# A change to a kernel

A Trainium2 kernel in Tile. Each change is traced through the code before it is run; then its result is given, and at the end why.

## The kernel

This version passes the check below. Parts that the changes do not touch are left out, as marked.

~~~python
import math
from contextlib import ExitStack
import concourse.bass as bass
import concourse.tile as tile
from concourse import mybir
from concourse.bass import ds
from concourse.masks import make_identity
from concourse._compat import with_exitstack
F32 = mybir.dt.float32
I32 = mybir.dt.int32
I16 = mybir.dt.int16
U8 = mybir.dt.uint8
BF16 = mybir.dt.bfloat16
AF = mybir.ActivationFunctionType
OP = mybir.AluOpType
AX = mybir.AxisListType
ENG = mybir.EngineType
PSUM = bass.MemoryType.PSUM
P = 128
S = 64
V = 32
V3 = 3 * V
D = S + V3
TB = 5
BG = 25
EG = BG * TB * P
BT = 3
EB = BT * P
W = 16
Q = 4
SB = 4 * BT
SIDE = SB
AHEAD = 5 * SB
NF = 4
MARGIN = 128
NO = 16
NWT = 224
NPR = 2 * S + 3 * V3
ROWS = 4 * W
ROW = 4 * D
OFF_FIRST = 63
OFF_EVERY = 54
OFF_LEAD = 51
OFF_MARGIN = 2
LOT = 32
RAWS = 20
RAW_FIRST = 24
RAW_EVERY = 30
RAW_STEPS = [RAW_FIRST + RAW_EVERY * r for r in range(RAWS)]
RAW_TILES = (0, 1, 3, 4)
RAW_TILE0 = Q * RAW_FIRST
CYC = [(i, (i + 1) % 3, (i + 2) % 3) for i in range(3)]
PIECE = {k: n for n, k in enumerate(
# ... lines 54 to 76 left out
):
    nc = tc.nc
    N = x.shape[0]
    NT = attr.shape[1]
    NP = NT * P
    G = src.shape[0]
    GT = src.shape[2]
    TT = G * GT
    NB = -(-TT // BT)
    RATE = round(N / NB)
    assert NP >= N - 1 + W
    consts = ctx.enter_context(tc.tile_pool(name="consts", bufs=1))
    dram = ctx.enter_context(tc.tile_pool(name="dram", bufs=1, space=bass.MemoryType.DRAM))
    h_tab = dram.tile([N, D], F32, name="h_tab")
    NG = -(-NB // NO)
    bounds = dram.tile([1, NG * NO], I32, name="bounds")
    raw_tab = dram.tile([RAWS, P, Q * D], F32, name="raw_tab")
    of_tile = dram.tile([1, NB * BT], I32, name="of_tile")
    least = dram.tile([1, 1], I32, name="least")
# ... lines 96 to 98 left out
    rel = consts.tile([P, TT], I16, name="rel")
    rows = consts.tile([NG, NO], I32, name="rows")
    early = consts.tile([1, 1], F32, name="early")
    zero = consts.tile([P, 1], F32, name="zero")
    nc.vector.memset(zero, 0.0)
    ones = consts.tile([1, P], F32, name="ones")
    nc.vector.memset(ones, 1.0)
    again = consts.tile([1, 1], I32, name="again")
    redo = consts.tile([1, 1], I32, name="redo")
    loads = ctx.enter_context(tc.tile_pool(name="loads", bufs=2))
    ends = ctx.enter_context(ExitStack())
    ends_pool = ends.enter_context(tc.tile_pool(name="ends", bufs=1))
    def quads(halves):
        out = []
        for t in range(0, max(halves), 2):
            out.append([(half, u) for half in range(2) for u in range(t, t + 2) if u < halves[half]])
        return out
    CT = 2 * SIDE
    chunks = [(c, (SIDE, SIDE)) for c in range(0, TT - CT + 1, CT)]
    left = len(chunks) * CT
    if left < TT:
        assert BT <= TT - left < 2 * BT
        chunks.append((left, (BT, TT - left - BT)))
    def tile_of(c, half, u):
        return chunks[c][0] + u // BT * 2 * BT + half * BT + u % BT
    steps = []
    for c, (_, halves) in enumerate(chunks):
        for i, slots in enumerate(quads(halves)):
            steps.append((c, i, [(tile_of(c, half, u), half, u) for half, u in slots]))
    slot_of = {}
    for _, _, tiles in steps:
        for t, _, _ in tiles:
            slot_of[t] = len(slot_of)
    aheads = {}
    def ahead(t):
        a0 = t // AHEAD * AHEAD
        if a0 not in aheads:
            n = min(AHEAD, TT - a0)
            idx = loads.tile([P, AHEAD], I32, name="idx")
            eat = loads.tile([P, AHEAD, 4], F32, name="eat")
            k = 0
            while k < n:
                g, u = divmod(a0 + k, GT)
                m = min(n - k, GT - u)
# ... lines 143 to 148 left out
    def index(t):
        a0, idx, _ = ahead(t)
        return idx[:, t - a0:t - a0 + 1]
    def by_slots(out, of, n, f):
        m = n // SB
        for u in range(2 * BT if m else 0):
            o, i = out[:, u // 2 * Q + u % 2:u // 2 * Q + u % 2 + 1], of[:, u // BT * 2 * BT + u % BT:][:, :1]
            f(bass.AP(tensor=o.tensor, offset=o.offset,
                      ap=[o.ap[0], [SB * o.ap[1][0], m], [2 * o.ap[1][0], 2], *o.ap[2:]]),
              bass.AP(tensor=i.tensor, offset=i.offset,
                      ap=[i.ap[0], [SB * i.ap[1][0], m], [BT * i.ap[1][0], 2], *i.ap[2:]]),
              u // BT * 2, m)
        return m * SB
    ess = {}
    def load_chunk(c, queue=nc.sync):
        if c in ess:
            return
        t0, halves = chunks[c]
        es = ess[c] = loads.tile([2 * S, SIDE * P], F32, name="es")
        for half, n in enumerate(halves):
            to = es[half * S:(half + 1) * S]
            e0 = (t0 + half * BT) * P
            if n < BT:
                queue.dma_start(to[:, :n * P], es_t[:, e0:e0 + n * P])
# ... lines 173 to 179 left out
    ident = consts.tile([P, P], F32, name="ident")
    make_identity(nc, ident)
    iota_i = consts.tile([P, P], I32, name="iota_i")
    nc.gpsimd.iota(iota_i, pattern=[[1, P]], base=0, channel_multiplier=0)
    eps = consts.tile([P, 1], F32, name="eps")
    nc.vector.memset(eps, 1e-5)
    assert all(T % 6 == 0 for T in RAW_STEPS)
    raw_of = {T: r for r, T in enumerate(RAW_STEPS)}
    raw_cols = consts.tile([P, RAWS, 5], I32, name="raw_cols")
    lo_of = consts.tile([P, RAWS, 5], I32, name="lo_of")
    hi_of = consts.tile([P, RAWS, 5], I32, name="hi_of")
    iota_p = consts.tile([P, P], F32, name="iota_p")
    l1v = consts.tile([V3, V3], F32, name="l1v")
    nc.vector.memset(l1v, 0.0)
    def load_raw_columns(a, b):
        for r in range(a, b):
            t = steps[RAW_STEPS[r]][2][0][0]
            assert [u for u, _, _ in steps[RAW_STEPS[r]][2]] == [t + k for k in RAW_TILES]
            assert divmod(t, GT) == (r, RAW_TILE0 - 5 * r) and t + 5 <= (r + 1) * GT
        of = src[a][:, RAW_TILE0 - 5 * a:][:, :5]
        nc.sync.dma_start(raw_cols[:, a:b],
                          bass.AP(tensor=of.tensor, offset=of.offset,
                                  ap=[of.ap[0], [P * GT - 5, b - a], [1, 5]]))
    w1 = consts.tile([2 * S, 2 * S], F32, name="w1")
    nc.vector.memset(w1, 0.0)
    w2 = consts.tile([2 * S, NWT], F32, name="w2")
    l2 = consts.tile([P, 11, V3], F32, name="l2")
    nc.vector.memset(l2, 0.0)
    share = ends_pool.tile([1, NB], I32, name="share")
    nc.gpsimd.iota(share, pattern=[[RATE, NB]], base=0, channel_multiplier=0)
    row0 = ends_pool.tile([1, TT], I32, name="row0")
    bases_row = ends_pool.tile([1, NB], I32, name="bases_row")
    def load_bases():
        nc.vector.tensor_copy(bases_row, row0[:, :(NB - 1) * BT + 1:BT])
        nc.sync.dma_start(bounds[:, :NB], bases_row)
        even = NB // NO
        nc.sync.dma_start(rows[:even], bounds[0, :even * NO].rearrange("(g k) -> g k", k=NO))
        if even < NG:
            nc.sync.dma_start(rows[even:, :NB - even * NO], bounds[:, even * NO:NB])
    U = 4
    dt = ends_pool.tile([P, TT], I32, name="dt")
    lo = ends_pool.tile([P, NB], F32, name="lo")
    CH = 4 * U * P
    starts = list(range(0, N, CH))
    with tc.tile_pool(name="nodes", bufs=len(starts)) as nodes, tc.tile_pool(
        name="nodes_ps", bufs=6, space=PSUM
    ) as nps, tc.tile_pool(name="z_ps", bufs=2, space=PSUM) as zps:
        loaded = []
        def times(n, w):
            return bass.AP(tensor=w.tensor, offset=w.offset, ap=[[0, n], *w.ap])
        def load(c0):
            cn = min(CH, N - c0)
            quarters = 4 if cn == CH else 1
            assert quarters == 4 or cn <= U * P
            xa = nodes.tile([P, CH], F32, name="xa")
            nc.sync.dma_start(xa[:S, :cn], xs_t[:, c0:c0 + cn])
            nc.sync.dma_start(xa[S:, :cn], xv_t[:2 * V, c0:c0 + cn])
            xz = nodes.tile([P, U * P], F32, name="xz")
# ... lines 238 to 243 left out
        def load_maps():
            raw = ends_pool.tile([2 * S, NWT], F32, name="raw")
            for half in range(2):
                r = slice(half * S, (half + 1) * S)
                nc.sync.dma_start(w1[r, r], fc_w1)
            nc.sync.dma_start(raw, times(2, fc_w2))
            return raw
        def bases():
            base_f = ends_pool.tile([1, NB], F32, name="base_f")
            nc.vector.tensor_copy(base_f, bases_row)
            for b0 in range(0, NB, U * P):
                b1 = min(NB, b0 + U * P)
                ps = nps.tile([P, U, P], F32, name="hp").rearrange("p u c -> p (u c)")
                nc.tensor.matmul(ps[:, :b1 - b0], ones, base_f[:, b0:b1], start=True, stop=True)
                nc.scalar.copy(lo[:, b0:b1], ps[:, :b1 - b0])
            nc.vector.tensor_sub(share, bases_row, share)
            nc.vector.tensor_reduce(early, share, AX.X, OP.min)
            nc.vector.tensor_scalar(early, early, -float(MARGIN), None, op0=OP.is_lt)
        load_raw_columns(0, 4)
        at = consts.tile([P, NT], F32, name="at")
        nc.scalar.dma_start(at, attr)
        l1 = consts.tile([P, P], F32, name="l1")
        nc.vector.memset(l1, 0.0)
        l1z = consts.tile([P, P], F32, name="l1z")
        nc.vector.memset(l1z, 0.0)
        nc.scalar.dma_start(l1[:S, :S], lin1_ws)
        wv4 = ends_pool.tile([P, V], F32, name="wv4")
# ... lines 271 to 277 left out
        ath = consts.tile([P, NT], F32, name="ath")
# ... lines 279 to 289 left out
        def scale():
            for m, of, by in scales:
                nc.vector.tensor_scalar_mul(m, of, by)
            scales.clear()
        def gather_raw(r):
            rg = nodes.tile([P, Q, D], F32, name="raw_rows", bufs=10)
            for t, k in enumerate(RAW_TILES):
                nc.gpsimd.indirect_dma_start(
                    out=rg[:, t, :], out_offset=None, in_=x,
                    in_offset=bass.IndirectOffsetOnAxis(ap=raw_cols[:, r, k:k + 1], axis=0))
            nc.scalar.dma_start(raw_tab[r], rg.rearrange("p t d -> p (t d)"))
        raws = list(range(RAWS))
        for k, c0 in enumerate(starts):
# ... lines 303 to 306 left out
            ht = nodes.tile([P, 4 * U, D], F32, name="ht", bufs=3)
            nt = -(-cn // P)
            first = c0 // P
            full = cn // P
            for t0 in range(0, nt, U):
                ps = nps.tile([P, U, P], F32, name="hp")
                for t in range(t0, min(t0 + U, nt)):
                    n = min(P, cn - t * P)
                    nc.tensor.matmul(ps[:n, t - t0], xa[:, t * P:t * P + n], l1,
                                     start=True, stop=True)
                k = min(U, full - t0)
                nc.vector.tensor_mul(
                    ht[:, t0:t0 + k, :P], ps[:, :k],
                    at[:, first + t0:first + t0 + k, None].to_broadcast([P, k, P]))
                if t0 + k < nt <= t0 + U:
                    n = cn - full * P
                    nc.vector.tensor_scalar(ht[:n, full, :P], ps[:n, full - t0],
                                            at[:n, first + full:first + full + 1], None, op0=OP.mult)
            pz = zps.tile([P, U, 4, V], F32, name="pz")
# ... lines 326 to 344 left out
            if cn > full * P:
                nc.scalar.dma_start(h_tab[c0 + full * P:c0 + cn, :], ht[:n, full])
            for _ in range(3 if c0 < starts[-1] else len(raws)):
                gather_raw(raws.pop(0))
    for i in range(3):
# ... lines 350 to 360 left out
    scs = consts.tile([S, V3], F32, name="scs")
    nc.sync.dma_start(scs, sc_ws)
    scales.append((scs, scs, 1.0 / math.sqrt(S)))
    scv = consts.tile([V3, V3], F32, name="scv")
    nc.vector.memset(scv, 0.0)
    wv3 = ends_pool.tile([V3, V], F32, name="wv3")
# ... lines 367 to 372 left out
    for w, name in ((lin2_ws, "w2s"), (lin2_wv, "w2v")):
        n = w.shape[0] // V
        of_l2[name] = ends_pool.tile([P, n, w.shape[1]], F32, name=name)
        for a in range(4):
# ... lines 377 to 388 left out
    for to, part, pieces, w, r0, c0, by in maps:
        for k, piece in enumerate(pieces):
            four, at_p = divmod(PIECE[piece], 4)
            m = terms.setdefault((to, part, four), len(terms))
            at_r = at_p * V
            r = l2[at_r:at_r + V, m, c0:c0 + w.shape[1]]
            of = of_l2["w2s" if w is lin2_ws else "w2v"]
            scales.append((r, of[at_r:at_r + V, r0 // V + k], by))
    assert len(terms) == 11
    def relative(out, of, b0, m):
        l = lo[:, b0:b0 + 1]
        nc.vector.tensor_tensor(
            out, of, bass.AP(tensor=l.tensor, offset=l.offset,
                             ap=[l.ap[0], [4 * l.ap[1][0], m], [l.ap[1][0], 2]]), op=OP.subtract)
# ... lines 403 to 408 left out
    sums = ctx.enter_context(tc.tile_pool(name="sums", bufs=1))
    acc = sums.tile([V3, 2, NP], F32, name="acc")
    ZP = 16
    assert NP % ZP == 0
    def clear(k):
        c = slice(k * (NP // ZP), (k + 1) * (NP // ZP))
        nc.scalar.copy(acc[:, :, c], zero[:V3, :, None].to_broadcast([V3, 2, NP // ZP]))
    def hidden(pool, psum, es, halves, t0, n):
        ph = psum.tile([2 * S, Q * P], F32, name="ph", tag="misc")
        hid = pool.tile([2 * S, Q * P], F32, name="hid")
        ends = [max(0, min(n, m - t0)) for m in halves]
        assert ends[0] >= ends[1]
        for k, c0, c1 in ((2 * S, 0, ends[1]), (S, ends[1], ends[0])):
            if c1 > c0:
                c = slice(c0 * P, c1 * P)
                nc.tensor.matmul(ph[:k, c], w1[:k, :k], es[:k, t0 * P + c0 * P:t0 * P + c1 * P],
                                 start=True, stop=True)
                nc.scalar.activation(hid[:k, c], ph[:k, c], AF.Silu, scale=1.0 / math.sqrt(64))
        return hid
    def gather(pool, idx):
        hg = pool.tile([P, Q, D], F32, name="hg")
        for t, i in enumerate(idx):
            nc.gpsimd.indirect_dma_start(
                out=hg[:, t, :], out_offset=None, in_=h_tab,
                in_offset=bass.IndirectOffsetOnAxis(ap=i, axis=0))
        return hg
    def weights(psum, hid, slots):
        pw = psum.tile([P, Q, 256], F32, name="pw")
        n = len(slots)
        for t in sorted(range(n), key=lambda t: (slots[t][1], slots[t][0])):
            half, c = slots[t]
            r = slice(half * S, (half + 1) * S)
            nc.tensor.matmul(pw[:, t, :NWT], hid[r, c * P:(c + 1) * P], w2[r],
                             start=True, stop=True)
        return pw
    def products(pool, pw, hg, n, between=None):
        pr = pool.tile([P, Q, NPR], F32, name="pr", bufs=3)
# ... lines 446 to 453 left out
            between.pop(0)()
        for k, first in enumerate(("D0", "C0", "B0")):
            first = PIECE[first] * V
            nc.vector.tensor_mul(
                pr[:, :n, first:first + V3].rearrange("p t (i c) -> p t i c", i=3),
                pw[:, :n, None, 2 * S + k * V:2 * S + (k + 1) * V].to_broadcast([P, n, 3, V]),
                hg[:, :n, S:].rearrange("p t (i c) -> p t i c", i=3))
            if between:
                between.pop(0)()
        return pr
    def select(pool, r, e):
        oh = pool.tile([P, W], F32, name="oh")
        nc.vector.tensor_tensor(oh, r.to_broadcast([P, W]), iota, op=OP.is_equal)
        sel = pool.tile([P, 1, 4, W], F32, name="sel1")
        nc.vector.tensor_mul(sel, oh[:, None, None, :].to_broadcast([P, 1, 4, W]),
                             e[:, None, :, None].to_broadcast([P, 1, 4, W]))
        return sel
    sorted_eat = {}
    def by_slot(t):
        a0, _, eat = ahead(t)
        if a0 not in sorted_eat:
            n = min(AHEAD, TT - a0)
            eas = loads.tile([P, AHEAD, 4], F32, name="eas")
            m = by_slots(eas, eat, n, lambda o, i, b0, m: nc.scalar.copy(o, i))
            for k in range(m, n):
                o = slot_of[a0 + k] - a0
                nc.scalar.copy(eas[:, o], eat[:, k])
            sorted_eat[a0] = eas
        return sorted_eat[a0]
    def one_hot(pw, tiles):
        n = len(tiles)
        t0 = slot_of[tiles[0][0]]
        oh = pw[:, :n, NWT:NWT + W]
        nc.vector.tensor_tensor(oh, rel[:, t0:t0 + n, None].to_broadcast([P, n, W]),
                                iota[:, None, :].to_broadcast([P, n, W]), op=OP.is_equal)
        return oh
    def select_quad(pool, oh, tiles, by=None):
        n = len(tiles)
        u = slot_of[tiles[0][0]] % AHEAD
        e = by_slot(tiles[0][0])[:, u:u + n]
        if by is not None:
            scaled = pool.tile([P, Q, 4], F32, name="scaled", bufs=1)
            nc.vector.tensor_mul(scaled, e, by[:, :, None].to_broadcast([P, Q, 4]))
            e = scaled
        sel = pool.tile([P, Q, 4, W], F32, name="sel", bufs=3)
        nc.vector.tensor_mul(
            sel[:, :n], oh[:, :, None, :].to_broadcast([P, n, 4, W]),
            e[:, :, :, None].to_broadcast([P, n, 4, W]))
        return sel
    def add_tile(pa, half, sel, t, pr, start, stop):
        nc.tensor.matmul(pa[half * ROWS:(half + 1) * ROWS, :NPR],
                         sel[:, t].rearrange("p k w -> p (k w)"), pr, start=start, stop=stop)
    def turned(psum, sa, tt, t3, b, n):
        pt = psum.tile([P, 512], F32, name="pt", tag="misc")
        k = n * ROWS
        for four in range(4):
            c = min(P, NPR - four * P)
            nc.tensor.transpose(pt[:c, four * P:four * P + k], sa[:k, four * P:four * P + c],
                                ident[:k, :k])
        by = pt.rearrange("c (f b k n) -> c f k b n", f=4, b=2, k=4)
        nc.scalar.copy(tt[:, :6, b:b + n].rearrange("c (f k) b n -> c f k b n", f=2),
                       by[:, :2, 1:, :n])
        nc.scalar.copy(tt[:, 6, b:b + n], by[:, 2, 0, :n])
        nc.scalar.copy(t3[:, b:b + n], by[:V, 3, 0, :n])
    def second(pool, psum, tt, t3, nb):
        po = psum.tile([V3, 2, NO, W], F32, name="po", tag="misc")
        for k, to in enumerate("sv"):
            of = [key for key in terms if key[0] == to]
            for n, (_, part, four) in enumerate(of):
                assert part and four < 2 or not part and four >= 2
                a, b = (tt[:, four * 3 + part - 1 if part else 6], P) if four < 3 else (t3, V)
                nc.tensor.matmul(po[:, k, :nb], l2[:b, terms[to, part, four]], a[:, :nb],
                                 start=(n == 0), stop=(n == len(of) - 1))
        os = pool.tile([V3, 2, NO, W], F32, name="os", bufs=1)
        nc.scalar.copy(os[:, :, :nb], po[:, :, :nb])
        return os
    def add(base, os, b):
        window = acc[:, :, ds(base, W)]
        nc.vector.tensor_add(window, window, os[:, :, b])
    def finish(fin, psum, t0, nt, p, most=NF):
        whole = nt if p == P else nt - 1
        xt = fin.tile([P, most, D], F32, name="xt", bufs=2)
        held = []
        if whole < nt:
            nc.vector.memset(xt[:, whole], 0.0)
        parts = [(slice(t0 * P, (t0 + whole) * P), slice(0, whole), P)] if whole else []
        if whole < nt:
            parts.append((slice((t0 + whole) * P, (t0 + whole) * P + p), slice(whole, nt), p))
        for nodes_of, k, n in parts:
            nc.sync.dma_start(xt[:n, k], x[nodes_of, :].rearrange("(t p) d -> p t d", p=n))
        def turn(k):
            if not held:
                held.extend(fin.tile([P, most, *shape], F32, name=name) for name, shape in (
                    ("sg", [V3]), ("y", [D]), ("st", [6]), ("mv", [2]), ("rs", [])))
            sg, y = held[:2]
            c = (t0 + k) * P
            half = ath[:, t0 + k:t0 + k + 1]
            pp = psum.tile([P, 2, V3], F32, name="pp", tag="misc")
            for m in range(2):
                nc.tensor.transpose(pp[:, m], acc[:, m, c:c + P], ident[:V3, :V3])
            nc.scalar.activation(sg[:, k], pp[:, 0], AF.Tanh, scale=half)
            nc.scalar.activation(sg[:, k], sg[:, k], AF.Identity, scale=half, bias=half)
            def rest():
                nc.vector.tensor_mul(y[:, k, :S], pp[:, 0, :S], sg[:, k, :S])
                nc.vector.tensor_mul(
                    y[:, k, S:].rearrange("p (c i) -> p i c", i=3),
                    pp[:, 1].rearrange("p (i c) -> p i c", i=3),
                    sg[:, k, None, S:].to_broadcast([P, 3, V]))
            return rest
        def residual():
            y = held[1]
            nc.vector.tensor_add(y[:, :nt], y[:, :nt], xt[:, :nt])
        def moments():
            _, y, st, mv, _ = held
            for k in range(nt):
                nc.vector.bn_stats(st[:, k], y[:, k])
            for k in range(nt):
                nc.vector.bn_aggr(mv[:, k], st[:, k])
        def root():
            mv, rs = held[3:]
            nc.scalar.activation(rs[:, :nt], mv[:, :nt, 1], AF.Sqrt, bias=eps)
        def norm():
            _, y, _, mv, rs = held
            nc.vector.reciprocal(rs[:, :nt], rs[:, :nt])
            for k in range(nt):
                nc.vector.tensor_scalar(y[:, k], y[:, k], mv[:, k, 0:1], rs[:, k:k + 1],
                                        op0=OP.subtract, op1=OP.mult)
        def store():
            y = held[1]
            for nodes_of, k, n in parts:
                nc.sync.dma_start(out[nodes_of, :].rearrange("(t p) d -> p t d", p=n), y[:n, k])
        return [lambda k=k: turn(k) for k in range(nt)] + [
            residual, moments, root, norm, lambda: None, lambda: None, store]
    tiles_of_nodes = -(-N // P)
    LAST = 2
    END = len(steps) - 5
    jobs = [(t, min(NF, tiles_of_nodes - LAST - t), P)
            for t in range(0, tiles_of_nodes - LAST, NF)]
    last_job = (tiles_of_nodes - LAST, LAST, N - (tiles_of_nodes - 1) * P)
    with tc.tile_pool(
        name="fin", bufs=1
    ) as fin, tc.tile_pool(
        name="late", bufs=2
    ) as late, tc.tile_pool(name="edge", bufs=2) as edge, tc.tile_pool(
        name="deep", bufs=4
    ) as deep, tc.tile_pool(name="off", bufs=1) as off_pool, tc.tile_pool(name="raw", bufs=1) as raw_pool, tc.tile_pool(name="pw_ps", bufs=2, space=PSUM) as pw_ps, tc.tile_pool(
        name="pa_ps", bufs=2, space=PSUM
    ) as pa_ps, tc.tile_pool(name="misc_ps", bufs=2, space=PSUM) as misc_ps:
        hids = {}
        def farthest(pool):
            far = pool.tile([P, 2], F32, name="far", bufs=1)
            def of(k, op):
                nc.vector.tensor_reduce(far[:, k:k + 1], rel, AX.X, op)
            def both():
                nc.vector.tensor_scalar(far[:, 0:1], far[:, 0:1], -float(W - 1), None, op0=OP.add)
                nc.vector.tensor_scalar(far[:, 1:2], far[:, 1:2], -1.0, None, op0=OP.mult)
                nc.vector.tensor_tensor(far[:, 0:1], far[:, 0:1], far[:, 1:2], op=OP.max)
                pf = misc_ps.tile([1, P], F32, name="pf", tag="misc")
                nc.tensor.transpose(pf, far[:, 0:1], ident)
                out = pool.tile([1, 1], F32, name="out_of", bufs=1)
                nc.vector.tensor_reduce(out, pf, AX.X, OP.max)
                nc.vector.tensor_scalar(again, out, 0.0, float(G), op0=OP.is_gt, op1=OP.mult)
                nc.vector.tensor_scalar(out, out, 0.0, None, op0=OP.is_gt)
                nc.vector.tensor_tensor(redo, early, out, op=OP.max)
            return {20: lambda: of(0, OP.max), 22: lambda: of(1, OP.min), 24: both}
        def fetch(n):
            if n + 12 < len(steps):
                for t, _, _ in steps[n + 12][2]:
                    ahead(t)
            if n + 6 < len(steps):
                c, i, _ = steps[n + 6]
                if i == 0:
                    load_chunk(c)
        class Off:
            def __init__(self):
                self.steps = list(range(OFF_FIRST, len(steps) - 12, OFF_EVERY))
                self.of = {}
                self.todo = []
                self.flat = h_tab.bitcast(U8).rearrange("n d -> (n d)")
            def begin(self, T):
                cols = loads.tile([P, Q], I32, name="cols")
                k = 0
                tiles = [t for t, _, _ in steps[T][2]]
                assert len(tiles) == Q
                while k < Q:
                    g, u = divmod(tiles[k], GT)
                    m = 1
                    while k + m < Q and tiles[k + m] == tiles[k] + m and u + m < GT:
                        m += 1
                    nc.sync.dma_start(cols[:, k:k + m], src[g][:, u:u + m])
                    k += m
                return cols
            def turn(self, cols):
                at_byte = loads.tile([P, Q], F32, name="at_byte", bufs=1)
                nc.vector.tensor_scalar(at_byte, cols, float(ROW), None, op0=OP.mult)
                pl = misc_ps.tile([Q, P], F32, name="pl", tag="misc")
                nc.tensor.transpose(pl, at_byte, ident)
                line = off_pool.tile([Q, P], I32, name="line", bufs=2)
                nc.vector.tensor_copy(line, pl)
                return line
            def fetch(self, T, line):
                hs = off_pool.tile([P, Q, D], F32, name="hs")
                self.of[T] = hs
                todo = []
                def lot(k, p0):
                    _, values = nc.values_load_multi_w_load_instructions(
                        line[k:k + 1, p0:p0 + LOT], engines=[ENG.SP], min_val=0,
                        max_val=(N - 1) * ROW, skip_runtime_bounds_check_because=
                        "every entry of src is the index of a node")
                    for j, v in enumerate(values):
                        nc.sync.dma_start(
                            hs[p0 + j:p0 + j + 1, k].bitcast(U8),
                            self.flat[ds(v, ROW)].rearrange("(o d) -> o d", o=1))
                        yield
                def every():
                    for k in range(Q):
                        for p0 in range(0, P, LOT):
                            yield from lot(k, p0)
                return every()
            def rows(self, n):
                return self.of.pop(n)
            def step(self, n):
                for T in self.steps:
                    if n == T - OFF_LEAD - 4:
                        self.cols = self.begin(T)
                    if n == T - OFF_LEAD - 1:
                        self.line = self.turn(self.cols)
                    if n == T - OFF_LEAD:
                        self.todo.append((T, self.fetch(T, self.line), [0]))
                if self.todo:
                    T, every, done = self.todo[0]
                    of = OFF_LEAD - OFF_MARGIN
                    upto = min(Q * P, -(-Q * P * (n + 1 - T + OFF_LEAD) // of))
                    while done[0] < upto:
                        next(every)
                        done[0] += 1
                    if done[0] == Q * P:
                        assert next(every, None) is None
                        self.todo.pop(0)
        turned_rows = {}
        attrs = {}
        def fetch_raw(n):
            if n + 8 in raw_of:
                T = n + 8
                rg = raw_pool.tile([P, Q, D], F32, name="rg", tag="rows", bufs=1)
                nc.sync.dma_start(rg.rearrange("p t d -> p (t d)"), raw_tab[raw_of[T]])
                attrs[T] = [rg]
        def raw_stage(T, k):
            r = raw_of[T]
            def flat():
                return raw_pool.tile([P, Q * P], F32, name="flat", bufs=2)
            def source(of, wide):
                o = of[:, r]
                return bass.AP(tensor=o.tensor, offset=o.offset,
                               ap=[o.ap[0], [3 * o.ap[1][0], 2], [o.ap[1][0], 2], [0, wide]])
            def row(wide):
                return iota_p[:, None, None, :wide].to_broadcast([P, 2, 2, wide])
            if k == 6:
                is_lo = flat()
                nc.vector.tensor_tensor(is_lo.rearrange("p (a b c) -> p a b c", a=2, b=2),
                                        row(P), source(lo_of, P), op=OP.is_equal)
                pt = misc_ps.tile([P, Q * P], F32, name="plo", tag="misc")
                for t in range(Q):
                    nc.tensor.transpose(pt[:, t * P:(t + 1) * P], is_lo[:, t * P:(t + 1) * P],
                                        ident)
                by_lo = flat()
                nc.scalar.copy(by_lo, pt)
                attrs[T].append(by_lo)
            elif k == 5:
                by_lo = attrs[T].pop()
                pat = misc_ps.tile([P, Q, P], F32, name="pat", tag="misc")
                for t in range(Q):
                    nc.tensor.matmul(pat[:, t, :NT], by_lo[:, t * P:(t + 1) * P], at,
                                     start=True, stop=True)
                is_hi = flat()[:, :Q * NT]
                nc.vector.tensor_tensor(is_hi.rearrange("p (a b c) -> p a b c", a=2, b=2),
                                        row(NT), source(hi_of, NT), op=OP.is_equal)
                is_hi = is_hi.rearrange("p (t c) -> p t c", t=Q)
                nc.vector.tensor_mul(is_hi, is_hi, pat[:, :, :NT])
                ae = raw_pool.tile([P, Q], F32, name="ae", bufs=1)
                nc.vector.tensor_reduce(ae, is_hi, AX.X, OP.add)
                attrs[T].append(ae)
            elif k in (4, 3):
# ... lines 737 to 739 left out
                pt = misc_ps.tile([P, Q * P], F32, name="prt", tag="misc")
                for t in range(Q):
                    nc.tensor.transpose(pt[:m, t * P:(t + 1) * P], rg[:, t, c], ident)
                xt = flat()
                nc.scalar.copy(xt[:m], pt[:m])
                attrs[T].append(xt)
            elif k in (2, 1):
                if k == 2:
                    turned_rows[T] = raw_pool.tile([P, Q, D], F32, name="hr", tag="rows", bufs=1)
# ... lines 749 to 751 left out
                ph = misc_ps.tile([P, Q, m], F32, name="prh", tag="misc")
# ... lines 753 to 756 left out
        def raw_stages(n):
            for k in (6, 5, 4, 3, 2, 1):
                if n + k in raw_of:
                    raw_stage(n + k, k)
        def hide(n):
            if n >= len(steps):
                return
            c, i, _ = steps[n]
            if i % 2:
                return
            load_chunk(c)
            hids[c, i // 2] = hidden(edge, misc_ps, ess[c], chunks[c][1], 2 * i, 4)
        CHN = 500
        def self_connection(c0):
            cn = min(CHN, N - c0)
            xs = loads.tile([S, CHN], F32, name="xs2", bufs=1)
            nc.sync.dma_start(xs[:, :cn], xs_t[:, c0:c0 + cn])
            xv = loads.tile([V3, CHN], F32, name="xv2", bufs=1)
            nc.sync.dma_start(xv[:, :cn], xv_t[:, c0:c0 + cn])
            def part(k, w, t):
                p = misc_ps.tile([V3, CHN], F32, name="psc", tag="misc")
                nc.tensor.matmul(p[:, :cn], w, t[:, :cn], start=True, stop=True)
                return lambda: nc.vector.tensor_add(acc[:, k, c0:c0 + cn], acc[:, k, c0:c0 + cn],
                                                    p[:, :cn])
            return [lambda: part(0, scs, xs), lambda: part(1, scv, xv)]
        pas = {}
        tts = {}
        turns = []
        maps_due, turns_due, adds = [], [], []
        def due(queue, n):
            out = []
            while queue and queue[0][0] <= n:
                out.append(queue.pop(0)[1:])
            return out
        def close(j, n):
            sa = late.tile([P, NPR], F32, name="sa")
            nc.scalar.copy(sa, pas.pop(j)[:, :NPR])
            turns_due.append((n + (2 if n < END else 1), j, sa))
        def turn_blocks(n, j, sa):
            if not turns:
                tts[0] = late.tile([P, 7, NO, W], F32, name="tt", bufs=1)
                tts[1] = late.tile([V, NO, W], F32, name="t3", bufs=1)
            turned(misc_ps, sa, tts[0], tts[1], len(turns), 2)
            turns.extend((2 * j, 2 * j + 1))
            if len(turns) == NO or NB - 2 * j - 2 in (26, 16, 6, 0):
                done = list(turns)
                turns.clear()
                maps_due.append((n + 1, done))
        def output(n, blocks):
            while adds:
                for a in add_up(adds[0][0]):
                    add(*a)
            os = second(late, misc_ps, tts[0], tts[1], len(blocks))
            at_base = {}
            run = sorted(blocks)
            while run:
                m = 1
                while m < len(run) and run[m] == run[0] + m and run[m] % NO:
                    m += 1
                _, values = nc.values_load_multi_w_load_instructions(
                    rows[run[0] // NO:run[0] // NO + 1, run[0] % NO:run[0] % NO + m], engines=[ENG.DVE], min_val=0, max_val=N - 1,
                    skip_runtime_bounds_check_because="every entry of dst is the index of a node")
                at_base.update(zip(run[:m], values))
                run = run[m:]
            adds.extend((n + (2 if n < END else 1), b, os, k, at_base[b]) for k, b in enumerate(blocks))
        assert NB % 2 == 0
        ended = set()
        def sum_up(n, tiles, pr, sel):
            for slot, (t, half, _) in sorted(enumerate(tiles), key=lambda k: (k[1][2], k[1][1])):
                b, m = divmod(t, BT)
                j = b // 2
                assert b % 2 == half
                if j not in pas and m == 0:
                    pas[j] = pa_ps.tile([P, 512], F32, name="pa")
                stop = m == BT - 1 or t == TT - 1
                add_tile(pas[j], half, sel, slot, pr[:, slot], start=(m == 0), stop=stop)
                if stop:
                    ended.add(b)
                    if {2 * j, 2 * j + 1} <= ended:
                        close(j, n)
        def add_up(n):
            if not adds or adds[0][0] > n:
                return []
            _, b, os, k, base = adds.pop(0)
            waiting.discard(b)
            return [(base, os, k)]
        waiting = set(range(NB))
        to_do = list(jobs)
        turning, doing = [], []
        def begin():
            if to_do and not turning and not doing:
                t, nt, p = to_do[0]
                end = (t + nt - 1) * P + p
                if not waiting or min(waiting) * RATE >= end + MARGIN:
                    job = finish(fin, misc_ps, *to_do.pop(0))
                    turning.extend(job[:nt])
                    doing.extend(job[nt:])
        with tc.manual_schedule(
            engines={ENG.PE, ENG.DVE, ENG.Activation, ENG.Pool, ENG.SP}):
            load_chunk(0)
            for n in range(12):
                for t, _, _ in steps[n][2]:
                    ahead(t)
            load_chunk(1)
            hide(0)
            waits = []
            pieces = list(range(0, N, CHN))
            products_due = []
            checks = farthest(late)
            off = Off()
            assert not set(off.steps) & set(raw_of)
            for n, (c, i, tiles) in enumerate(steps):
                if 2 <= n < 2 + ZP // 2:
                    for k in range(2):
                        clear(2 * (n - 2) + k)
                if n in checks:
                    checks[n]()
                fetch(n)
                fetch_raw(n)
                off.step(n)
                hg = (off.rows(n) if n in off.steps
                      else turned_rows.pop(n) if n in raw_of
                      else gather(deep, [index(t) for t, _, _ in tiles]))
                pw = weights(pw_ps, hids[c, i // 2], [(half, u - i // 2 * 4) for _, half, u in tiles])
                rest = turning.pop(0)() if turning else None
                step_on = not rest and doing.pop(0) if doing and not turning and not rest else None
                oh = one_hot(pw, tiles)
                pr = products(edge, pw, hg, len(tiles), [lambda: None, rest or (lambda: None)])
                sel = select_quad(edge, oh, tiles, attrs.pop(n)[1] if n in raw_of else None)
                for _ in range(2 if n < END else NO):
                    for a in add_up(n):
                        add(*a)
                if step_on:
                    step_on()
                begin()
                waits.append((tiles, pr, sel))
                while len(waits) > (2 if n < END else 1):
                    sum_up(n, *waits.pop(0))
                hide(n + 2)
                raw_stages(n)
                if n < END:
                    for blocks, in due(maps_due, n):
                        output(n, blocks)
                for j, sa in due(turns_due, n):
                    turn_blocks(n, j, sa)
                if n >= END:
                    for blocks, in due(maps_due, n + 1):
                        output(n, blocks)
                if products_due:
                    products_due.pop(0)()()
                if n % 30 == 13 and pieces:
                    products_due.extend([lambda: (lambda: None)] * 3 + self_connection(pieces.pop(0)))
            assert not pieces and not products_due
            last_steps = finish(fin, misc_ps, *last_job, most=LAST)
            n = len(steps)
            while waits:
                sum_up(n, *waits.pop(0))
            while turning or doing or to_do:
                for f in turning:
                    f()()
                for f in doing:
                    f()
                turning.clear()
                doing.clear()
                begin()
                assert turning or not to_do
            while turns_due or maps_due:
                n += 1
                for j, sa in due(turns_due, n):
                    turn_blocks(n, j, sa)
                for blocks, in due(maps_due, n + 1):
                    output(n, blocks)
            assert len(adds) <= NO
            while adds:
                for a in add_up(n + 2):
                    add(*a)
            for f in last_steps[:LAST]:
                f()()
            for f in last_steps[LAST:]:
                f()
        n_redo = nc.values_load(redo[0:1, 0:1], min_val=0, max_val=1)
        with tc.For_i(0, n_redo, 1):
            n_again = nc.values_load(again[0:1, 0:1], min_val=0, max_val=G)
            for t in range(BT):
                nc.sync.dma_start(of_tile[0].rearrange("(b t) -> b t", t=BT)[:, t:t + 1],
                                  bounds[0, :NB, None])
            with tc.For_i(0, n_again, 1) as g, tc.For_i(0, GT, 1) as k:
                t = g * GT + k
                idx = loads.tile([P, 1], I32, name="idx1", bufs=1)
                nc.sync.dma_start(idx, src[ds(g, 1), :, ds(k, 1)].rearrange("o p t -> p (o t)"))
                eat = loads.tile([P, 4], F32, name="eat1", bufs=1)
                nc.sync.dma_start(eat, ea[ds(g, 1), :, ds(k, 1)].rearrange("o p t k -> p (o t k)"))
                base0 = loads.tile([P, 1], I32, name="base1", bufs=1)
                nc.sync.dma_start(base0, of_tile[0:1, ds(t, 1)].to_broadcast([P, 1]))
                to = loads.tile([P, 1], I32, name="to1", bufs=1)
                nc.sync.dma_start(to, dst[:, ds(t, 1)])
                line = loads.tile([1, P], I32, name="line1", bufs=1)
                with nc.allow_non_contiguous_dma(reason="one tile's destinations"):
                    nc.sync.dma_start(line, dst[:, ds(t, 1)].rearrange("p o -> o p"))
                ends = loads.tile([1, 2], I32, name="ends1", bufs=1)
                for k, op in enumerate((OP.min, OP.max)):
                    nc.vector.tensor_reduce(ends[:, k:k + 1], line, AX.X, op)
                nc.sync.dma_start(least, ends[:, 0:1])
                low = loads.tile([P, 1], I32, name="low1", bufs=1)
                nc.sync.dma_start(low, least.to_broadcast([P, 1]))
                es = loads.tile([2 * S, SIDE * P], F32, name="es")
                nc.sync.dma_start(es[:S, :P], es_t[:, ds(t * P, P)])
                hid = hidden(edge, misc_ps, es, (1, 0), 0, 1)
                hg = gather(deep, [idx])
                pr = products(edge, weights(pw_ps, hid, [(0, 0)]), hg, 1)
                r = edge.tile([P, 1], F32, name="r", bufs=1)
                had = edge.tile([P, 2], F32, name="had", bufs=1)
                nc.vector.tensor_tensor(r, to, base0, op=OP.subtract)
                nc.vector.tensor_scalar(had[:, 0:1], r, 0.0, None, op0=OP.is_ge)
                nc.vector.tensor_scalar(had[:, 1:2], r, float(W), float(2 * NP), op0=OP.is_lt,
                                        op1=OP.mult)
                nc.vector.tensor_mul(had[:, 0:1], had[:, 0:1], had[:, 1:2])
                nc.vector.tensor_tensor(r, to, low, op=OP.subtract)
                nc.vector.tensor_add(r, r, had[:, 0:1])
                first = nc.values_load(ends[0:1, 0:1], min_val=0, max_val=N - 1)
                last = nc.values_load(ends[0:1, 1:2], min_val=0, max_val=N - 1)
                with tc.For_i(first, last + 1, W) as base:
                    base = nc.s_assert_within(
                        base, 0, N - 1, skip_runtime_bounds_check_because="it is at most `last`")
                    pa = pa_ps.tile([P, 512], F32, name="pa")
                    sel = select(late, r, eat)
                    add_tile(pa, 0, sel, 0, pr[:, 0], start=True, stop=True)
                    sa = late.tile([P, NPR], F32, name="sa")
                    nc.scalar.copy(sa[:ROWS], pa[:ROWS, :NPR])
                    tt = late.tile([P, 7, NO, W], F32, name="tt", bufs=1)
                    t3 = late.tile([V, NO, W], F32, name="t3", bufs=1)
                    turned(misc_ps, sa, tt, t3, 0, 1)
                    add(base, second(late, misc_ps, tt, t3, 1), 0)
                    nc.vector.tensor_scalar_add(r, r, -float(W))
            for pool, job, most in [(fin, job, NF) for job in jobs] + [(fin, last_job, LAST)]:
                job_steps = finish(pool, misc_ps, *job, most=most)
                for f in job_steps[:job[1]]:
                    f()()
                for f in job_steps[job[1]:]:
                    f()
_WEIGHTS = ["lin1_ws", "lin1_wv", "fc_w1", "fc_w2", "sc_ws", "sc_wv", "lin2_ws", "lin2_wv"]
def kernel(**inputs):
    import numpy as _np
    import concourse.bacc as _bacc
    import concourse.tile as _tile
    from concourse import mybir as _mybir
    from concourse.bass_utils import run_bass_kernel_spmd as _run
    def given(name):
        return _np.asarray(inputs[name])
    x, src, dst = given("x"), given("src"), given("dst")
    n, e = x.shape[0], src.shape[0]
    nt = -(-(n - 1 + W) // P)
    attr = _np.zeros(nt * P, x.dtype)
    attr[:n] = given("node_vec1")[:, 0]
    tiles = BG * TB
    laid = {
        "x": x,
        "xs_t": x[:, :S].T,
        "xv_t": x[:, S:].reshape(n, V, 3).transpose(2, 1, 0).reshape(V3, n),
        "attr": attr.reshape(nt, P).T,
        "src": src.reshape(-1, tiles, P).transpose(0, 2, 1),
        "dst": dst.reshape(-1, P).T,
# ... lines 1019 to 1025 left out
    for name, a in laid.items():
        a = _np.ascontiguousarray(a)
        arrays[f"in_{name}_dram"] = a
        args.append(nc.dram_tensor(f"in_{name}_dram", a.shape, _mybir.dt.from_np(a.dtype),
                                   kind="ExternalInput").ap())
    args.append(nc.dram_tensor("out_0_dram", x.shape, F32, kind="ExternalOutput").ap())
# ... lines 1032 to 1036 left out
~~~

## The check

Each version is built for the chip and then run in the instruction-level simulator with its race detector on. The run must end, and the outputs must be finite and agree with the reference within bounds. A version can fail by a data race, a semaphore race, a deadlock, NaN or inf, wrong values, a read of memory that it has not written, or a refusal by the build. The simulator fills memory that was never written with NaN and refuses most reads of bytes that still belong to an earlier tile. Tile gives a tile its slot at its first write; tiles of one tag take their slots in the order in which the code first writes them, while other ready work may be reordered; a deadlock over slots is found when the kernel is built.

## Change 1, to the kernel above

~~~diff
--- before.py
+++ after.py
@@ -911,29 +911,28 @@
             n = len(steps)
             while waits:
                 sum_up(n, *waits.pop(0))
-            while turning or doing or to_do:
-                for f in turning:
-                    f()()
-                for f in doing:
-                    f()
-                turning.clear()
-                doing.clear()
-                begin()
-                assert turning or not to_do
-            while turns_due or maps_due:
+            assert not to_do and len(doing) == 7
+            for f in turning:
+                f()()
+            turning.clear()
+            while turns_due:
                 n += 1
                 for j, sa in due(turns_due, n):
                     turn_blocks(n, j, sa)
-                for blocks, in due(maps_due, n + 1):
-                    output(n, blocks)
-            assert len(adds) <= NO
+            for f in doing[:2]:
+                f()
+            for blocks, in due(maps_due, n + 1):
+                output(n, blocks)
+            assert len(adds) <= NO and not maps_due
             while adds:
                 for a in add_up(n + 2):
                     add(*a)
             for f in last_steps[:LAST]:
                 f()()
-            for f in last_steps[LAST:]:
+            last = last_steps[LAST:]
+            for f in (*last[:2], doing[2], last[2], *doing[3:], *last[3:]):
                 f()
+            doing.clear()
         n_redo = nc.values_load(redo[0:1, 0:1], min_val=0, max_val=1)
         with tc.For_i(0, n_redo, 1):
             n_again = nc.values_load(again[0:1, 0:1], min_val=0, max_val=G)
~~~

### Trace

1. The diff has one file and one hunk, in the tail after the step loop.
 - The drain loop `while turning or doing or to_do` goes. In its place come `assert not to_do and len(doing) == 7`, then the remaining `turning` entries.
 - `while turns_due or maps_due` becomes `while turns_due`, with `output` moved after it. `doing[:2]` (residual, moments) is issued between the two.
 - `not maps_due` joins the assert before the adds.
 - The last job's turns follow the adds as before. The order is then `last[:2], doing[2], last[2], *doing[3:], *last[3:]`.
 - Tiles touched: `fin` tags `sg`, `y`, `st`, `mv`, `rs`, `xt`; `late` tags `sa`, `tt`, `t3`, `os`; PSUM tag `misc`; `acc`.

2. Can the new asserts fail while tracing? Shapes are not printed, so sizes must be inferred.
 - `assert BT <= TT - left < 2 * BT`, the raw-column assert (G at least 20), `cn <= U * P` for a short last load, and `n % 30 == 13` with CHN = 500 fit G = 25 and N = 12500.
 - That gives TT = 3125, NB = 1042, RATE = 12, 130 full chunks plus (3, 2), so 782 steps and END = 777.
 - There are 98 node tiles, so the jobs start at 0, 4, ..., 92. The last of them has nt = 4 and end = 12288, so `min(waiting) * 12 >= 12416` needs 1035.

3. Timing of that job.
 - Pair j = 517 (blocks 1034, 1035) has its last tile in step 776. At n = 777 `waits` shrinks to 1, so that step is summed and `close` puts it due at 778.
 - At 778 `turn_blocks` finds NB - 2j - 2 = 6, and the same step runs `output`. At 779 the range of NO adds them all.
 - `min(waiting)` is then 1036 and `begin()` starts job 92. Steps 780 and 781 each take one turn.
 - The loop ends with two turns left, seven entries in `doing`, and `to_do` empty. On these inferred sizes the first assert holds.

4. Does the shortened drain lose a block?
 - Pairs 518 and 519 are turned at 780 and 781. Pair 520 gets its final tile in step 781, which is summed after the loop with n = 782, so its turn is due at 783.
 - `while turns_due` runs once, with n = 783. `turn_blocks` reaches remainder 0 and appends `(784, done)`.
 - `due(maps_due, n + 1)` takes it, `output` leaves six adds due at 784, and `add_up(n + 2)` takes all six. `not maps_due` holds, and no block is left out.

5. Are job 92's sums complete when its remaining turns read `acc`? They read columns up to 12288, and blocks below 1036 were added at 779 or before. The later blocks rest on the sorted-destination margin, as in the removed loop, and the early/redo path covers a miss. The last job's turns still follow every add. Nothing changes here.

6. Which tiles does `doing` hold across the last job? `turn` fills `held` at its first call:
 `held.extend(fin.tile([P, most, *shape], F32, name=name) ...)`, with names `sg`, `y`, `st`, `mv`, `rs` and no `bufs`. The pool is `tc.tile_pool(name="fin", bufs=1)`.
 - Both jobs call `finish(fin, ...)`, so each name has one slot. The smaller `most=LAST` gives no second slot, since tiles of a tag share slots sized to the largest.
 - `xt` alone has `bufs=2`: job 92 and the last job take one each, so its residual reads the right data.

7. Uses of job 92's `y`, in the new code order.
 - Writes by the two remaining turns, then `residual` (DVE) and `moments` (DVE read).
 - Then the last job's turns: `nc.vector.tensor_mul(y[:, k, :S], pp[:, 0, :S], sg[:, k, :S])`, the first write of the new `y`.
 - Only later come `doing[2]` (root), `doing[3]` = `norm`, which reads and writes the old `y` on DVE, and `doing[6]` = `store`, a DMA from the old `y` on the SP queue.
 - The slot is free only when the old tile's last accessor, that store, is done. The new first write therefore waits for the old store, the old store waits for the old norm, and the old norm is written after the new write on the same engine.

8. Could the old norm be issued ahead of the new write?
 - Everything here sits inside `with tc.manual_schedule(engines={ENG.PE, ENG.DVE, ENG.Activation, ENG.Pool, ENG.SP})`, which names DVE. By that name DVE keeps the code's order, and the hand-staged loop depends on it. Its body is not printed.
 - At run time the DVE queue does not help either: the Trainium skill's TensorE page calls ACT and DVE strict FIFO, so a norm queued behind a waiting write cannot overtake it.
 - The cycle is: new `y` write, old store, old norm, new `y` write.

9. Do other tags show the same pattern?
 - `sg` closes: the old tile's last reader is the `rest()` of job 92's last turn, which precedes the last job's Tanh.
 - `st` closes too: `moments` of job 92 is its last user, and it is issued before the new `bn_stats`.
 - `mv` does not close. The new `bn_aggr` in `last[1]` precedes `doing[2]` (root reads `mv[:, :nt, 1]`) and the old norm, so it forms a second cycle.
 - `rs` does not close. `last[2]` writes the new `rs` before `doing[3]` takes the reciprocal of the old one.

10. Could it surface as stale data or a race instead? Tile adds the release wait on the shared slot, so the new write is held back and does not overwrite live bytes. No unordered access results.
 Operands and engines are the same calls as before, and no tile grows, so space and legality are unaffected.

11. Forecast: the asserts are expected to hold on the inferred sizes and the blocks are all added, but interleaving two jobs over the single-slot tags `y`, `mv` and `rs` needs two live tiles in one slot. With DVE kept in code order, the first write of the last job's `y` waits on a store that depends on a later DVE norm. A slot deadlock found at build is the expected first failure. The remaining doubt is whether the builder may move the old norm forward.

Verdict before the run: it deadlocks (chance of passing: 7 in 100).

### Result

The version deadlocked.

~~~text
DeadlockException: Deadlock detected!
Tile y_60737 (needed by I-60746, InstTensorTensor from kernel.py::557) is waiting for a slot of tag 'y' (without tag= or offset=, a tile's tag is its name) of pool 'fin' (bufs=1); all of that tag's slots are held by y_60589.
If the tiles on a line above must be live at the same time, raise bufs= for their tag or give some of them another tag.
  line 1031, in kernel: with _tile.TileContext(nc) as tc:
~~~

## Trying a fix

Steps 6 to 9 found it: y_60737, wanted by the DVE product I-60746, waits on y_60589, the single `fin` slot's holder. `mv` and `rs` close the same cycle. Each needs a second place; the last `y` can borrow the finished `hs` slot instead of new space.

~~~diff
--- before.py
+++ after.py
@@ -544,6 +544,11 @@
         def turn(k):
             if not held:
-                held.extend(fin.tile([P, most, *shape], F32, name=name) for name, shape in (
-                    ("sg", [V3]), ("y", [D]), ("st", [6]), ("mv", [2]), ("rs", [])))
+                held.extend(
+                    off_pool.tile([P, most, D], F32, name="y", tag="hs")
+                    if name == "y" and most < NF
+                    else fin.tile([P, most, *shape], F32, name=name, bufs=bufs)
+                    for name, shape, bufs in (
+                        ("sg", [V3], 1), ("y", [D], 1), ("st", [6], 1),
+                        ("mv", [2], 2), ("rs", [], 2)))
             sg, y = held[:2]
             c = (t0 + k) * P
~~~

The last `y` now waits only for the final `hs` user, an edge step already issued, and `mv` and `rs` hold both jobs. `sg` and `st` close in order, as step 9 holds. The `hs` slot does not grow, since two rows of D fit in four; the second `mv` and `rs` slots add tens of bytes per partition. The remaining risks are an almost full SBUF and a hidden ordering fault in the tail; both look small. Chance of passing: 88 in 100.

The patched version passed the check.

The run confirms that the patch cures the fault, with the interleaving kept; the patched version was not run on a chip. It does not test the `mv` and `rs` slots apart from `y`. "`mv` and `rs` close the same cycle" is wrong of `rs`, which did not need a second slot. The patch gives up tens of bytes per partition and ties the last `y` to `hs`; the raw pool's `rows` slot was another place.

## Why change 1 failed

The rule comes from the code and the message: a pool opened with `bufs=1` gives a tag one slot unless the `tile()` call names its own `bufs`, as `xt` does, and the next tile's first write waits until the last access of the tile before it is done. In the original kernel the single slots were safe, because `for f in doing: f()` ran through `store` before `for f in last_steps[:LAST]`.

On a chip. The build stops while the instructions are being ordered, so no program exists and nothing reaches a chip.

The trace in hindsight. Steps 6 and 7 decided it, with step 8's code order on DVE.

Step 9 goes too far on one tag: "`rs` does not close" is true of the code order, but it is listed as the same pattern as `y`, a cycle. Under step 8's own per-engine order, the new root waits on Activation while the old norm proceeds on DVE, needing only work issued before that root; `rs` alone makes no cycle. Step 11 repeats it in "`y`, `mv` and `rs`". The `mv` cycle is sound by the code, but no run tested it alone; the patched version gives `mv` two slots.

Recounted, 782 steps, END 777, block 1035 and the drain at 783 hold on the inferred sizes. Step 2's sizes and step 8's reading of `manual_schedule` were guesses; the result supports the latter.

To carry over. When a change interleaves two jobs that share the slots of a tag, find for each tag the old tile whose slot the new tile must take, and list the new tile's first write and the old tile's last access. If the write comes earlier on an engine kept in code order and the old access is, or depends on, later work of that engine, it is a slot deadlock.
